# A change to a kernel

A Trainium2 kernel in raw Bass. Each change is traced through the code before it is run; then its result is given, and at the end why.

## The inputs

From the reference program:

~~~python
kernel_name = 'mk_adaln_d2_jaxref_r4_6a6db6'
~~~

The reference program's inputs, by name, type and shape:

~~~text
L0_attn_x: float32 [4, 1024, 256]
L0_attn_Wk: float32 [4, 128, 256]
L0_attn_Wq: float32 [4, 128, 256]
L0_attn_Wv: float32 [4, 128, 256]
L0_attn_W_out: float32 [256, 512]
L0_attn_b_out: float32 [256]
L0_ffn_weight: float32 [256, 256]
L0_ffn_bias: float32 [256]
L0_c: float32 [4, 256]
L0_wmod: float32 [256, 1536]
L1_attn_in_proj_w: float32 [256, 1024]
L1_attn_conv_w: float32 [512, 1, 4]
L1_attn_conv_b: float32 [512]
L1_attn_x_proj_w: float32 [512, 33]
L1_attn_dt_proj_w: float32 [1, 512]
L1_attn_dt_proj_b: float32 [512]
L1_attn_A_log: float32 [512, 16]
L1_attn_D_param: float32 [512]
L1_attn_c_proj_w: float32 [512, 256]
L1_ffn_wf: float32 [256, 256]
L1_ffn_uf: float32 [256, 256]
L1_ffn_bf: float32 [256]
L1_ffn_wi: float32 [256, 256]
L1_ffn_ui: float32 [256, 256]
L1_ffn_bi: float32 [256]
L1_ffn_wc: float32 [256, 256]
L1_ffn_uc: float32 [256, 256]
L1_ffn_bc: float32 [256]
L1_ffn_wo: float32 [256, 256]
L1_ffn_uo: float32 [256, 256]
L1_ffn_bo: float32 [256]
L1_ffn_in_c: float32 [256]
L1_c: float32 [4, 256]
L1_wmod: float32 [256, 1536]
~~~

## The kernel

This version passes the check below. Parts that the changes do not touch are left out, as marked.

~~~python
from collections import namedtuple
from contextlib import ExitStack
import concourse.bass as bass
from concourse import mybir
F32 = mybir.dt.float32
BF16 = mybir.dt.bfloat16
I32 = mybir.dt.int32
ALU = mybir.AluOpType
ACT = mybir.ActivationFunctionType
AX = mybir.AxisListType
P = 128
B, T, E = 4, 1024, 256
KE = E // P
J = T // P
HEADS = 4
DILATION = [1, 2, 4, 8]
DV = 128
NORM = DV ** -0.5
# ... lines 19 to 21 left out
BLOCK = 32
HALF = 512
EPS = 1e-5
NEG = -1e30
GATES = ["f", "i", "c", "o"]
# ... lines 27 to 33 stand in the diff
COLVECS = [(0, 0, 1), (1, 0, 1), (1, 3, 4)]
NQUANT = 9
Y, X0, X1, Y0 = 3, 5, 6, 7
LOADS = ["cin_in", "wmod1_in", "small_in", "attn_in", "rest_in", "xin", "xrow_in", "rowmod_in", "gate1_in", "dtx_in"]
# ... lines 38 to 51 stand in the diff
    due = [next(c, None) for c in chains]
    for quarter in range(4 * first, 4 * last):
        for i, c in enumerate(chains):
# ... lines 55 to 57 left out
def build(nc, d):
    with ExitStack() as ctx:
        def sb(name, shape, dt=F32):
            return ctx.enter_context(nc.sbuf_tensor(name, shape, dt))
        names = LOADS + STORES + START + ATTENTION + MAMBA + SCAN + RECURRENT + END
        S = namedtuple("S", names)(*[ctx.enter_context(nc.semaphore(n)) for n in names])
        ln = {site: LN(*[ctx.enter_context(nc.semaphore(site + "_" + n)) for n in LN._fields]) for site in SITES}
# ... lines 65 to 68 left out
        ps = ctx.enter_context(nc.psum_tensor("ps", [P, 8, HALF], F32))
# ... lines 70 to 81 left out
        bias_rows = sb("bias_rows", [P, 3, E])
# ... lines 83 to 87 left out
        neghalf, half_col = consts[:, 0:JH], consts[:, JH:JH + 1]
        modT = sb("modT", [P, 12, B])
        rowmod = sb("rowmod", [P, 4, E])
        rowmod1 = sb("rowmod1", [P, 1, E])
        gbias = sb("gbias", [P, E])
        cT = sb("cT", [P, KE, T])
        norm = {s: (sb("stats" + s, [P, JH, 6]), sb("mv" + s, [P, JH, 2]), sb("vn" + s, [P, 2, JH]), sb("rn" + s, [P, 2, JH]))
                for s in SITES}
        nblk = JH * E // BLOCK
        amax = sb("amax", [P, nblk])
        qsc = sb("qsc", [P, nblk])
        qinv = sb("qinv", [P, nblk])
        smax = sb("smax", [P, 8])
# ... lines 101 to 103 left out
        arena = sb("arena", [P, 34900])
        used = [0]
        def carve(n):
            o = used[0]
            used[0] += n
            assert used[0] <= arena.shape[1], used[0]
# ... lines 110 to 115 stand in the diff
            return a.rearrange("p (k t) -> p k t", t=TH)
        K = [carve(JH * E) for _ in range(4)]
        qT, hn2 = K[0].rearrange("p (a t) -> p a t", a=2), rows_view(K[0])
        kT, scr, hn3 = K[1].rearrange("p (a t) -> p a t", a=2), K[1], rows_view(K[1])
        hn1, vs, xd = rows_view(K[2]), K[2].rearrange("p (a g v) -> p a g v", a=2, v=P), rows_view(K[2])
        prob, tmpB = K[3].rearrange("p (a g m) -> p a g m", a=2, m=P), rows_view(K[3])
        att_flat = carve(JH * E)
# ... lines 123 to 125 left out
        hnA_flat = carve(JH * E)
        hnA, px = rows_view(hnA_flat), rows_view(hnA_flat)
# ... lines 128 to 130 left out
        tmpA = rows_view(gate_flat["f"])
        xrows = [rows_view(carve(JH * E)) for _ in range(3)]
# ... lines 133 to 152 left out
        wn, wqd, wscr = (xc_flat[:, 2 * E * i:2 * E * (i + 1)] for i in range(3))
        pxs = [[rows_view(a) for a in K[0:3]] + [px],
# ... lines 155 to 162 left out
        def two(a, q):
            return a[:, 2 * q:2 * q + 2, :]
        def two_rows(bank):
            return ps[:, bank, :].rearrange("p (j e) -> p j e", j=2)
# ... lines 167 to 188 left out
        def sp_start():
# ... lines 190 to 196 left out
            sp.dma_start(wn.rearrange("p (j e) -> p j e", e=E), d["ffn_w"]).then_inc(S.small_in, 16)
            sp.dma_start(xrows[0], half_rows(0)).then_inc(S.xrow_in, 16)
# ... lines 199 to 203 left out
            sp.dma_start(rowmod[:], mod_d[0:1, 0:4, :].broadcast_to([P, 4, E])).then_inc(S.rowmod_in, 16)
            sp.wait_ge(S.mod1_out, 16)
            sp.dma_start(rowmod1[:], mod_d[0:1, 4:5, :].broadcast_to([P, 1, E])).then_inc(S.gate1_in, 16)
        def sp_before(h):
            t = before(h)
            if h:
# ... lines 210 to 212 left out
                sp.wait_ge(S.xbias, 2 * h - 1)
                if h >= 3:
                    sp.wait_ge(S.xr_out, 16 * (h - 2))
                    sp.wait_ge(ln["ln4"].hn, 2 * (h - 2))
                sp.dma_start(xrows[h % 3], half_rows(h)).then_inc(S.xrow_in, 16)
                if h % 2 == 0:
# ... lines 219 to 228 stand in the diff
            t = after(g)
            yield t + 5
            if g < G - 2:
                sp.wait_ge(S.resA, 2 * g + 2)
                sp.dma_start(xr_d[g].rearrange("(p j) e -> p j e", j=JH), xrows[g % 3]).then_inc(S.xr_out, 16)
            if g % 2 and g < G - 1:
                sp.wait_ge(S.resA, 2 * g + 2)
# ... lines 236 to 242 stand in the diff
            if hf == 0:
                yield after(G - 2) + 8.5
                sp.wait_ge(S.z_ev, 4 * G)
                sp.wait_ge(S.res1, 2 * G)
                sp.wait_ge(S.xbias, 2 * G)
                sp.wait_ge(ln["ln3"].out, 2 * G)
                for b in range(B):
                    sp.dma_start(gates1[:, b, :], mod_d[b:b + 1, GB1, :].broadcast_to([P, E])).then_inc(fin_in[0], 16)
            else:
# ... lines 252 to 254 left out
                sp.wait_ge(S.inp, STEPS * (G - 1) + NS)
                sp.wait_ge(S.decay, 2 * STEPS * (G - 1) + 2 * NS)
            for b in range(B - 1):
                g = 2 * b + hf
                sp.wait_ge(S.px_out, 16 * (g + 1))
                sp.dma_start(pxs[hf][b], px_d[g].rearrange("(p j) e -> p j e", j=JH)).then_inc(fin_in[hf], 16)
                sp.wait_ge(S.xr_out, 16 * (g + 1))
                sp.dma_start(xrs[hf][b], xr_d[g].rearrange("(p j) e -> p j e", j=JH)).then_inc(fin_in[hf], 16)
            for b in range(B):
                yield after(G - 2 + hf) + 29.5 + b
                sp.wait_ge(S.fin_sum, 4 * hf + b + 1)
                sp.dma_start(d["out"][b, TH * hf:TH * (hf + 1), :].rearrange("(p j) e -> p j e", j=JH),
                             xrs[hf][b]).then_inc(S.out, 16)
        def sp_scan(step, quarter):
            m = step + 4
            if quarter == 0 and 0 <= m < G * STEPS:
# ... lines 271 to 275 left out
                sp.dma_start(b_at[:, m % 3, :], bc_d[h, s:s + 1, :].broadcast_to([P, TH])).then_inc(brow_in[m % 3], 16)
            m = step + 2
            if quarter == 0 and 0 <= m < G * STEPS:
# ... lines 279 to 281 left out
                sp.dma_start(c_at[:, m % 3, :], bc_d[h, NS + s:NS + s + 1, :].broadcast_to([P, TH])).then_inc(crow_in[m % 3], 16)
# ... lines 283 to 286 left out
        def pe_transposes(src, k, bank, done):
            for j in range(JH):
                x = pe.transpose(ps[:, bank, j * P:(j + 1) * P], src[:, j, k * P:(k + 1) * P], identF[:])
            x.then_inc(done, 1)
# ... lines 291 to 301 left out
        def pe_start():
# ... lines 303 to 317 left out
            pe.wait_ge(S.wq_step, NQUANT)
# ... lines 319 to 323 left out
        def pe_heads(w, a, bank, done):
# ... lines 325 to 328 left out
            x.then_inc(done, 1)
        def pe_values(a, bank):
# ... lines 331 to 335 left out
            x.then_inc(S.v_mm, 1)
        def pe_scores(a, bank):
# ... lines 338 to 342 left out
            x.then_inc(S.s_mm, 1)
# ... lines 344 to 347 left out
        def pe_op(q, bank):
            heads = {0: att[:, 0, :], 1: att[:, 1, 0:256], 2: att[:, 1, 256:384], 3: att3[:]}
            for j in (2 * q, 2 * q + 1):
                hs = {0: (0, 1, 2, 3), 1: (0,), 2: (0, 1), 3: (0,)}[j]
                for h in hs:
                    step = (4, 2, 1, 1)[h]
# ... lines 354 to 357 left out
        def pe_before(h):
# ... lines 359 to 364 left out
            pe.wait_ge(ln["ln1"].hn, 2 * h + 2)
# ... lines 366 to 373 left out
            pe.wait_ge(ln["ln1"].out, 2 * h + 2)
# ... lines 375 to 380 left out
            pe.wait_ge(S.q_ev, 2 * h + 1)
            pe.wait_ge(S.k_ev, 2 * h + 1)
            pe_scores(0, X0)
            yield t + 5
            pe_heads(wqT, 1, X1, S.q_mm)
            yield t + 5.75
            pe.wait_ge(S.q_ev, 2 * h + 2)
            pe_heads(wkT, 1, X1, S.k_mm)
            yield t + 6.5
            pe.wait_ge(S.k_ev, 2 * h + 2)
            pe_values(0, X1)
            yield t + 6.75
            pe.wait_ge(S.e_ev, 2 * h + 1)
            pe_scores(1, X0)
            yield t + 7.75
            pe.wait_ge(S.v_ev, 2 * h + 1)
            pe_attended(0, X1)
            yield t + 8.5
            pe.wait_ge(S.e_ev, 2 * h + 2)
            pe_values(1, X0)
            yield t + 9.25
            pe.wait_ge(S.v_ev, 2 * h + 2)
            pe.wait_ge(S.att_ev, 2 * h + 1)
            pe_attended(1, X1)
            yield t + 10
            pe.wait_ge(S.att_ev, 2 * h + 2)
# ... lines 407 to 420 stand in the diff
                for j in (2 * q, 2 * q + 1):
                    for k in range(KE):
                        x = pe.matmul(ps[:, X0 + q, (j % 2) * E:(j % 2 + 1) * E], hB1[:, k, j * P:(j + 1) * P],
# ... lines 424 to 435 stand in the diff
                    pe.wait_ge(ln["ln3"].out, 2 * h + 2)
                if kd >= 2:
                    pe.wait_ge(S.xc, 4 * h + kd - 1)
                for k in range(KE):
# ... lines 440 to 446 stand in the diff
                if kd != 1:
                    pe.wait_ge(S.xc, 4 * h + max(kd + 1, 3))
                x = pe.matmul(ps[0:2 * NS + 1, X0, :], xpw[:, kd, :], xc[:, kd, :], start=(kd == 0), stop=(kd == KD - 1))
            x.then_inc(S.bc_mm, 1)
        def pe_z(h, kd):
            for k in range(KE):
                x = pe.matmul(ps[:, Y0, :], inw[:, k, DI + kd * P:DI + (kd + 1) * P], hB3[:, k, :],
                              start=(k == 0), stop=(k == KE - 1))
            x.then_inc(S.z_mm, 1)
        def pe_after(g):
            t = after(g)
            if g >= 0:
                for q in range(2):
                    yield t + (1, 2.25)[q]
                    pe.wait_ge(S.gated, 4 * g + 4)
                    if q:
                        pe.wait_ge(S.cp_tmp, 2 * g + 1)
                    elif g:
                        pe.wait_ge(S.px, 2 * g)
                    else:
                        pe.wait_ge(S.z_ev, 4)
                    for j in (2 * q, 2 * q + 1):
                        for kd in range(KD):
                            x = pe.matmul(ps[:, Y0, (j % 2) * E:(j % 2 + 1) * E], y2T[:, kd, j:TH:JH], cpw[:, kd, :],
                                          start=(kd == 0), stop=(kd == KD - 1))
                    x.then_inc(S.cp_mm, 1)
            if g < G - 1:
                for kd in range(KD):
# ... lines 475 to 477 left out
                    elif g >= 0:
                        pe.wait_ge(S.cp_tmp, 2 * g + 2)
                    else:
                        pe.wait_ge(S.ffnT, 1)
                    if kd == 0:
                        pe.wait_ge(ln["ln3"].out, 2 * (g + 1) + 2)
# ... lines 484 to 487 left out
            pe.wait_ge(ln["ln4"].hn, 2 * g + 2)
            if g < G - 1:
                pe.wait_ge(S.z_ev, 4 * (g + 1) + 4)
            else:
                pe.wait_ge(S.cp_tmp, 2 * g + 2)
            pe_transposes(hnA, 0, Y0, ln["ln4"].mm)
            yield t + 8.5
            pe.wait_ge(ln["ln4"].out, 2 * g + 1)
            pe_transposes(hnA, 1, Y0, ln["ln4"].mm)
            for n in range(6):
                gate, mt = "fic"[n // 2], n % 2
# ... lines 499 to 501 left out
                else:
                    pe.wait_ge(ln["ln4"].out, 2 * g + 2)
# ... lines 504 to 515 left out
            for q in range(2):
                yield t + 26 + q
                if q:
                    pe.wait_ge(S.px, 2 * g + 1)
# ... lines 520 to 525 left out
                x.then_inc(S.px_mm, 1)
            if g >= G - 2:
# ... lines 528 to 532 left out
                else:
                    pe.wait_ge(S.fin_add, B)
# ... lines 535 to 538 left out
                x.then_inc(S.om, 1)
        def pe_scan(step, quarter):
# ... lines 541 to 544 left out
            if quarter == 0:
                if s == 0:
                    if m:
                        pe.wait_ge(S.gated, 4 * g + 2 * p)
# ... lines 549 to 563 left out
        def act_ln_rows(site, dst, src, h, j):
            L = ln[site]
            rn = norm[site][3]
            for jj in (j, j + 1):
                x = act.activation(dst[:, jj, :], src[:, jj, :], ACT.Identity, bias=rn[:, 1, jj:jj + 1], scale=rn[:, 0, jj:jj + 1])
            x.then_inc(L.hn, 1)
        def act_ln_cols(site, dst, bank, k, layer_col, b, blocks):
            if blocks:
                out, src = dst[:, k, :].rearrange("e (s n) -> e n s", n=8), ps[:, bank, :].rearrange("e (n s) -> e n s", n=8)
            else:
                out, src = dst[:, k, :].rearrange("e (p j) -> e j p", j=JH), ps[:, bank, :].rearrange("e (j p) -> e j p", j=JH)
            act.activation(out, src, ACT.Identity, bias=modT[:, layer_col + k, b:b + 1],
                           scale=modT[:, layer_col + 2 + k, b:b + 1]).then_inc(ln[site].out, 1)
        def act_start():
# ... lines 578 to 580 left out
            act.dma_start(bias_rows[:], d["bias_rows"].rearrange("(o a) e -> o a e", o=1).broadcast_to([P, 3, E])).then_inc(S.attn_in, 16)
# ... lines 582 to 589 left out
            yield before(0) + 11
            act.wait_ge(S.small_in, 48)
            act.activation(negA[:], negA[:], ACT.Exp).then_inc(S.exp_A, 1)
# ... lines 593 to 599 stand in the diff
        def act_before(h):
            t, b = before(h), h // 2
            for j in (0, 2):
# ... lines 603 to 605 left out
                act.wait_ge(ln["ln1"].nb, h + 1)
                act_ln_rows("ln1", hn1, xin, h, j)
            for k in range(KE):
                yield t + 3 + k / 4
                if h == 0:
                    act.wait_ge(S.modT, 1)
                act.wait_ge(ln["ln1"].mm, 2 * h + k + 1)
# ... lines 613 to 625 stand in the diff
                act.wait_ge(S.res1, 2 * h)
            act_exp(0, h, 0)
# ... lines 628 to 630 left out
            act.wait_ge(S.k_mm, 2 * h + 2)
            act.activation(kT[:, 1, :], ps[:, X1, :], ACT.Copy).then_inc(S.k_ev, 1)
            yield t + 7.75
            act.wait_ge(S.nmax, 2 * h + 2)
# ... lines 635 to 639 left out
            act.activation(att[:, 0, :], ps[:, X1, :], ACT.Copy).then_inc(S.att_ev, 1)
            yield t + 9.75
# ... lines 642 to 657 stand in the diff
                    act.wait_ge(S.z_mm, 4 * h)
# ... lines 659 to 665 stand in the diff
                act.activation(xb[:, kd, TAPS - 1:TAPS - 1 + TH], x, ACT.Copy)
                act.activation(x, x, ACT.Identity, bias=vec("convb", kd),
# ... lines 668 to 688 stand in the diff
                act.wait_ge(S.u, 2 * h)
# ... lines 690 to 696 stand in the diff
            for kd in range(2, KD):
                x = act.activation(dt[:, kd, :], dtx, ACT.Relu, bias=vec("dtb", kd), scale=vec("dtw", kd))
            x.then_inc(S.dt_relu, 1)
        def act_after(g):
            t = after(g)
            if g < G - 1:
                for kd in range(KD):
# ... lines 704 to 707 left out
                    act.activation(sz[:, kd, :], ps[:, Y0, :], ACT.Tanh, scale=0.5).then_inc(S.z_tanh, 1)
                    if kd == 1 and g >= 0:
                        yield from act_ln4_rows(g)
            elif g >= 0:
                yield from act_ln4_rows(g)
            if g < 0:
                return
            for k in range(KE):
                yield t + 8 + k
                act.wait_ge(ln["ln4"].mm, 2 * g + k + 1)
                act_ln_cols("ln4", hA, Y0, k, 8, g // 2, False)
            for n in range(6):
                gate, mt = "fic"[n // 2], n % 2
# ... lines 721 to 724 left out
                act.activation(gates[gate][:, mt, :], ps[:, Y0, :], ACT.Tanh, bias=vec("b" + gate, mt),
                               scale=1.0 if gate == "c" else 0.5).then_inc(S.g_ev, 1)
                if mt and gate != "c":
# ... lines 728 to 733 stand in the diff
                act.wait_ge(ln["ln4"].nb, g + 1)
                if 0 < g < G - 1:
                    act.wait_ge(S.px_out, 16 * g)
                elif g == G - 1:
                    act.wait_ge(S.fin_sum, B)
                act_ln_rows("ln4", hnA, xrows[g % 3], g, j)
        def act_final(hf):
            for b in range(B):
                yield after(G - 2 + hf) + 29 + b / 2
                n = B * hf + b
                act.wait_ge(S.fin_add, n + 1)
                act.activation(pxs[hf][b], pxs[hf][b], ACT.Tanh).then_inc(S.fin_tanh, 1)
        def act_decay(n):
            if not 0 <= n < 2 * G * STEPS:
                return
            m, q = n // 2, n % 2
            g, p, s = m // STEPS, m % STEPS // NS, m % NS
# ... lines 751 to 755 left out
            act.activation(state_bank(n), dt[:, 2 * p + q, :], ACT.Exp, scale=negA[:, 2 * p + q, s:s + 1]).then_inc(S.decay, 1)
        def act_scan(step, quarter):
            if quarter or not -1 <= step < G * STEPS:
                return
            m = step - 1
            if m >= 0:
                act.wait_ge(S.prod, m + 1)
            act_decay(2 * step + 1)
            act_decay(2 * step + 2)
# ... lines 765 to 767 left out
        def dve_stats(site, src, h):
            stats = norm[site][0]
            for j in range(JH):
                x = dve.bn_stats(stats[:, j, :], src[:, j, :])
            x.then_inc(ln[site].stats, 1)
        def dve_moments(site, h):
            L = ln[site]
            stats, mv, vn, _ = norm[site]
            dve.wait_ge(L.stats, h + 1)
            for j in range(JH):
                x = dve.bn_aggr(mv[:, j, :], stats[:, j, :])
            x.then_inc(L.aggr, 1)
# ... lines 780 to 796 stand in the diff
            yield times[2]
            dve.wait_ge(step, at + 5)
            dve.tensor_scalar(scr_, scr_, 1.0, 1.5 * 2 ** 20, ALU.max, ALU.mult).then_inc(step, 1)
# ... lines 800 to 811 stand in the diff
            dve.tensor_copy(modT[:, own, :].rearrange("p c b -> p (c b)"),
                            ps[:, bank, own.start * B:own.stop * B]).then_inc(S.modcol, 1)
            dve.wait_ge(S.modcol, n)
            for v in vectors:
                dve.tensor_scalar(modT[:, v * 4 + 2:v * 4 + 4, :], modT[:, v * 4 + 2:v * 4 + 4, :], 1.0, None,
                                  ALU.add).then_inc(S.modT, 1)
        def dve_start():
# ... lines 819 to 822 left out
            dve.wait_ge(S.ident, 1)
            dve.tensor_copy(identB[:], identF[:]).then_inc(S.masks_bf, 1)
# ... lines 825 to 831 stand in the diff
                dve.wait_ge(S.modrow_mm, n // 2 + 1)
                dve.tensor_copy(modr[:, n:n + 2, :].rearrange("b v e -> b (v e)"), ps[0:B, 2 + n // 2, :]).then_inc(S.modrow, 1)
            dve.wait_ge(S.modrow, 3)
            dve.tensor_scalar(msgn, modr, 0.0, 2.0, ALU.is_ge, ALU.mult).then_inc(S.modrow_step, 1)
            dve.wait_ge(S.modrow_step, 1)
            dve.tensor_scalar(msgn, msgn, -1.0, None, ALU.add).then_inc(S.modrow_step, 1)
            dve.wait_ge(S.modrow_step, 2)
            dve.tensor_scalar(modr[:, CB0, :], modr[:, CB0, :], 1.0, None, ALU.add).then_inc(S.modrow_step, 1)
            for v in (GA0, GB0, GA1, GB1):
                dve.tensor_tensor(modr[:, v, :], modr[:, v, :], msgn[:, v, :], ALU.mult).then_inc(S.modrow_step, 1)
            dve.wait_ge(S.modrow_step, 7)
            for v in (GA0, GB0, GA1, GB1):
                dve.scalar_tensor_tensor(modr[:, v, :], modr[:, v, :], 0.25, msgn[:, v, :], ALU.max,
                                         ALU.mult).then_inc(S.modrow_step, 1)
            yield t + 14.5
            dve.wait_ge(S.wq_mm, 1)
            dve.tensor_copy(ffnT[:].rearrange("p k e -> p (k e)"), ps[:, Y0, :]).then_inc(S.ffnT, 1)
            dve.wait_ge(S.exp_A, 1)
            dve.tensor_scalar(negA[:], negA[:], -1.0, None, ALU.mult).then_inc(S.negA, 1)
            for k in range(KE):
                dve.tensor_copy(cT[:, k, :], vec("c0", k).broadcast_to([P, T])).then_inc(S.c0, 1)
# ... lines 853 to 862 stand in the diff
            yield t + 0.25
            dve.wait_ge(S.xin, 32 * (h + 1))
            dve_stats("ln1", xin, h)
            yield t + 0.75
            dve_moments("ln1", h)
            for a in range(2):
# ... lines 869 to 877 stand in the diff
                dve.wait_ge(S.v_mm, 2 * h + a + 1)
                dve.wait_ge(S.rsum, 2 * h + a + 1)
                dve.tensor_tensor(vs[:, a, :, :], ps[:, X1 - a, :].rearrange("p (g v) -> p g v", v=P),
                                  ssum[:, 4 * a:4 * a + 4].unsqueeze(2).broadcast_to([P, 4, P]), ALU.mult).then_inc(S.v_ev, 1)
# ... lines 882 to 923 stand in the diff
                dve.tensor_copy(xb[:, :, 0:TAPS - 1], xb[:, :, TH:TH + TAPS - 1]).then_inc(S.pad, 1)
            else:
# ... lines 926 to 932 stand in the diff
                        if tap:
                            dve.wait_ge(S.conv, 12 * h + 3 * kd + tap)
# ... lines 935 to 941 stand in the diff
                        dve.wait_ge(S.u, 2 * h)
                    else:
                        dve.wait_ge(S.wq_mm, 1)
                    dve.scalar_tensor_tensor(xc[:, kd, :], xb[:, kd, 0:TH], 1.0, ps[:, X0 + kd % 2, :], ALU.add,
                                             ALU.mult).then_inc(S.xc, 1)
        def dve_z(h, kd):
            dve.wait_ge(S.z_tanh, 4 * h + kd + 1)
            dve.scalar_tensor_tensor(sz[:, kd, :], sz[:, kd, :], 1.0, ps[:, Y0, :], ALU.add, ALU.mult).then_inc(S.z_ev, 1)
        def dve_after(g):
            t = after(g)
            if g >= 0:
                xrow = xrows[g % 3]
                for q in range(2):
# ... lines 955 to 962 stand in the diff
                if g < G - 1:
                    yield t + 4.25 + kd
                    dve_z(g + 1, kd)
# ... lines 966 to 987 stand in the diff
                dve.tensor_tensor(xrs[hf][b], xrs[hf][b], pxs[hf][b], ALU.add).then_inc(S.fin_sum, 1)
        def dve_gate(m):
            g, p = m // STEPS, m % STEPS // NS
            dve.wait_ge(S.y, 2 * m + 2)
            dve.wait_ge(S.z_ev, 4 * g + 4)
            for q in range(2):
                dve.tensor_tensor(y2T[:, 2 * p + q, :], ps[:, Y + q, :], sz[:, 2 * p + q, :], ALU.mult).then_inc(S.gated, 1)
        def dve_scan(step, quarter):
            m = step
            if quarter == 2 and m % NS == 0 and 0 < m <= G * STEPS:
                dve_gate(m - 1)
            if not 0 <= m < G * STEPS:
                return
            if quarter < 2:
# ... lines 1002 to 1005 left out
                if m // STEPS % 2:
                    first = carried[:, m % STEPS, quarter:quarter + 1]
                    dve.wait_ge(S.carry, STEPS * (m // STEPS // 2) + m % STEPS + 1)
                else:
                    first = 0.0
                dve.tensor_tensor_scan(state_bank(n), state_bank(n), inp[:, m % 3, quarter, :], first, ALU.mult,
                                       ALU.add).then_inc(S.scan, 1)
            elif quarter == 2:
                dve.wait_ge(S.scan, 2 * m + 2)
                dve.wait_ge(crow_in[m % 3], 16 * (m // 3 + 1))
                if m // STEPS % 2 == 0:
                    for q, states in state_pairs(m):
                        x = dve.tensor_copy(carried[:, m % STEPS, q:q + states.shape[1]], states[:, :, TH - 1])
# ... lines 1019 to 1021 left out
                for q, states in state_pairs(m):
                    n = states.shape[1]
                    x = dve.tensor_tensor(hc[:, m % 2, q:q + n, :], states, c_at[:, m % 3:m % 3 + 1, :].broadcast_to([P, n, TH]), ALU.mult)
# ... lines 1025 to 1027 left out
            in_time(chains + [dve_final(0), dve_final(1)], dve_scan, FIRST, LAST)
        def pool_rstd(site, h):
            L = ln[site]
# ... lines 1031 to 1043 stand in the diff
            pool.memset(identF[:], 0.0).then_inc(S.ident0, 1)
            pool.memset(neghalf, -0.5).then_inc(S.consts, 1)
            pool.memset(half_col, 0.5).then_inc(S.consts, 1)
# ... lines 1047 to 1051 left out
            for step in range(3):
                pool.wait_ge(S.mask_step, 1 + 4 * step)
                for h, dil in enumerate(DILATION):
                    L = J // dil
                    mk = maskf[:, h, :].rearrange("p (b l) -> p b l", l=L)
                    pattern, base, mult = (([[-L, P // L], [-1, L]], 0, 1), ([[L, P // L], [0, L]], L - 1, -1),
                                           ([[-L, P // L], [0, L]], 0, 1))[step]
                    pool.affine_select(out=mk, in_=mk, compare_op=ALU.is_ge, fill=NEG, base=base,
                                       pattern=pattern, channel_multiplier=mult).then_inc(S.mask_step, 1)
            yield t + 6
            pool.wait_ge(S.small_in, 48)
            pool.tensor_scalar(vecs[:, VEC["D"]:VEC["D"] + 8], vecs[:, VEC["D"]:VEC["D"] + 8], 0.5, None, ALU.mult).then_inc(S.halved, 1)
            pool.wait_ge(S.rest_in, 16 * 11)
            pool.tensor_scalar(xpw[:], xpw[:], 0.5, None, ALU.mult).then_inc(S.halved, 1)
            pool.wait_ge(S.halved, 2)
            pool.tensor_scalar(xpw[:, :, 0:NS], xpw[:, :, 0:NS], 0.5, None, ALU.mult).then_inc(S.halved, 1)
            for n in range(2):
                pool.tensor_scalar(two(cpw, n), two(cpw, n), 0.5, None, ALU.mult).then_inc(S.halved, 1)
        def pool_before(h):
            t = before(h)
            xrow = xrows[h % 3]
# ... lines 1073 to 1076 left out
            yield t + (8 if h == 0 else 4)
            if h == 0:
                pool.wait_ge(S.attn_in, 80)
# ... lines 1080 to 1104 stand in the diff
            pool.wait_ge(S.g_sig, 2 * g + 1)
            if g < 2:
                pool.wait_ge(S.c0, 2)
            pool.tensor_tensor(gates["f"], gates["f"], c_of(g), ALU.mult).then_inc(S.c_f, 1)
# ... lines 1109 to 1111 left out
            pool.tensor_tensor(gates["i"], gates["i"], gates["c"], ALU.mult).then_inc(S.i_g, 1)
# ... lines 1113 to 1115 left out
            pool.tensor_tensor(c_of(g), gates["f"], gates["i"], ALU.add).then_inc(S.c_new, 1)
        def pool_final(hf):
            for b in range(B):
                yield after(G - 2 + hf) + 29.5 + b / 2
                n = B * hf + b
                x = pxs[hf][b]
                pool.wait_ge(S.fin_tanh, n + 1)
                pool.wait_ge(fin_in[0], 16 * 10)
                pool.tensor_tensor(x, x, gates1[:, b:b + 1, :].broadcast_to([P, JH, E]), ALU.mult).then_inc(S.fin_gate_pool, 1)
        def pool_scan(step, quarter):
            m = step + 2
            if quarter or not 0 <= m < G * STEPS:
# ... lines 1128 to 1134 left out
            pool.tensor_tensor(inp[:, m % 3, :, :], u[:, 2 * p:2 * p + 2, :], b_at[:, m % 3:m % 3 + 1, :].broadcast_to([P, 2, TH]),
                               ALU.mult).then_inc(S.inp, 1)
# ... lines 1137 to 1186 left out
~~~

## The check

Each version is built for the chip and then run in the instruction-level simulator with its race detector on. The run must end, and the outputs must be finite and agree with the reference within bounds. A version can fail by a data race, a semaphore race, a deadlock, NaN or inf, wrong values, a read of memory that it has not written, or a refusal by the build. The simulator fills memory that was never written with NaN and refuses most reads of bytes that still belong to an earlier tile.

## Change 1, to the kernel above

~~~diff
--- before.py
+++ after.py
@@ -27,7 +27,7 @@
 VEC = {"conv": 0, "convb": 16, "dtb": 20, "D": 24, "bf": 28, "bi": 30, "bc": 32, "c0": 34, "dtw": 36}
 G, TH, JH = 2 * B, 512, 4
 STEPS = 2 * NS
-LEAD = 4.5
+LEAD = 5.25
 FIRST, LAST = -STEPS - 8, STEPS * G + STEPS + 4
 ROWVECS = [(0, 2), (0, 3), (0, 4), (0, 5), (1, 2), (1, 5)]
 GA0, SB0, CB0, GB0, GA1, GB1 = range(6)
@@ -38,14 +38,14 @@
 STORES = ["mod0_out", "mod1_out", "px_out", "xr_out", "bc_out"]
 START = ["consts", "ident0", "ident", "mask_step", "silu_c", "modcol_mm", "modcol", "modT", "modrow_mm", "modrow",
          "modrow_step", "masks_bf", "wq_step", "wq_mm", "ffnT", "exp_A", "negA", "c0", "halved", "diagD"]
-ATTENTION = ["q_mm", "k_mm", "q_ev", "k_ev", "v_mm", "s_mm", "smax", "nmax", "e_ev", "rsum", "v_ev",
+ATTENTION = ["q_mm", "k_mm", "q_ev", "k_ev", "v_mm", "s_mm", "nmax", "e_ev", "rsum", "v_ev",
              "att_mm", "att_ev", "gbias", "xbias", "op_mm", "op_tmp", "res0", "n2a", "n2b", "q_step", "xd_mm", "xdT",
              "ffn_mm", "ffn_tmp", "res1"]
 MAMBA = ["pad", "xb_mm", "xc_init", "conv", "xc_tanh", "xc", "z_mm", "z_tanh", "z_ev", "bc_mm", "bc_sb", "dt_abs",
          "dt_relu", "sp_exp", "sp_ln", "dt_add", "u"]
 SCAN = ["decay", "carry", "inp", "scan", "prod", "dx", "y", "gated"]
 RECURRENT = ["cp_mm", "cp_tmp", "resA", "g_mm", "g_ev", "g_sig", "px_mm", "px", "c_f", "i_g", "c_new"]
-END = ["om", "fin_add", "fin_tanh", "fin_gate_pool", "fin_gate_dve", "fin_sum", "out"]
+END = ["om", "om_bias", "fin_add", "fin_tanh", "fin_gate_pool", "fin_gate_dve", "fin_sum", "out"]
 LN = namedtuple("LN", "stats aggr veps rstd nb hn mm out")
 SITES = ("ln1", "ln2", "ln3", "ln4")
 def in_time(chains, scan_part, first, last):
@@ -110,6 +110,8 @@
             return arena[:, o:o + n]
         def v32(a):
             return a.rearrange("p (n b) -> p n b", b=BLOCK)
+        def per_block(a, n):
+            return a[:, 0:n].unsqueeze(2).broadcast_to([P, n, BLOCK])
         def rows_view(a):
             return a.rearrange("p (j e) -> p j e", e=E)
         def cols_view(a):
@@ -219,10 +221,10 @@
                     sp.wait_ge(S.xbias, 2 * h)
                     sp.wait_ge(S.res1, 2 * h)
                     sp.dma_start(rowmod[:], mod_d[h // 2:h // 2 + 1, 0:4, :].broadcast_to([P, 4, E])).then_inc(S.rowmod_in, 16)
-            yield t + 30.25
+            yield t + 31
             sp.wait_ge(S.bc_sb, h + 1)
             sp.dma_start(bc_d[h], bc_sb).then_inc(S.bc_out, 16)
-            yield t + 30.5
+            yield t + 31.25
             sp.wait_ge(S.bc_out, 16 * (h + 1))
             sp.dma_start(dtx, bc_d[h, 2 * NS:2 * NS + 1, :].broadcast_to([P, TH])).then_inc(S.dtx_in, 16)
         def sp_after(g):
@@ -236,7 +238,7 @@
                 b = (g + 1) // 2
                 sp.dma_start(rowmod1[:], mod_d[b:b + 1, 4:5, :].broadcast_to([P, 1, E])).then_inc(S.gate1_in, 16)
             if g < G - 2:
-                yield t + 28.5
+                yield t + 28.75
                 sp.wait_ge(S.px, 2 * g + 2)
                 sp.dma_start(px_d[g].rearrange("(p j) e -> p j e", j=JH), px).then_inc(S.px_out, 16)
         def sp_final(hf):
@@ -407,14 +409,14 @@
             pe_op(0, X0)
             yield t + 10.5
             pe_op(1, X1)
-            yield t + 17.75
+            yield t + 18.5
             pe.wait_ge(S.q_step, NQUANT * (h + 1))
             pe.wait_ge(S.op_tmp, 2 * h + 2)
             pe_transposes(xd, 0, X0, S.xd_mm)
-            yield t + 18
+            yield t + 18.75
             pe_transposes(xd, 1, X1, S.xd_mm)
             for q in range(2):
-                yield t + 19 + q / 2
+                yield t + 19.75 + q / 2
                 if h == 0:
                     pe.wait_ge(S.ffnT, 1)
                 pe.wait_ge(S.xdT, 2 * h + 2)
@@ -424,12 +426,12 @@
                                       ffnT[:, k, :], start=(k == 0), stop=(k == KE - 1))
                 x.then_inc(S.ffn_mm, 1)
             for k in range(KE):
-                yield t + 23 + k / 4
+                yield t + 23.75 + k / 4
                 pe.wait_ge(ln["ln3"].hn, 2 * h + 2)
                 pe.wait_ge(S.ffn_tmp, 2 * h + k + 1)
                 pe_transposes(hn3, k, X0 + k, ln["ln3"].mm)
             for kd in range(KD):
-                yield t + (24.25, 24.75, 26.5, 27)[kd]
+                yield t + (25, 25.5, 27.25, 27.75)[kd]
                 if kd == 0:
                     if h == 0:
                         pe.wait_ge(S.rest_in, 16 * 11)
@@ -440,7 +442,7 @@
                     x = pe.matmul(ps[:, X0 + kd % 2, :], inw[:, k, kd * P:(kd + 1) * P], hB3[:, k, :],
                                   start=(k == 0), stop=(k == KE - 1))
                 x.then_inc(S.xb_mm, 1)
-            yield t + 29.25
+            yield t + 30
             if h == 0:
                 pe.wait_ge(S.halved, 5)
             for kd in range(KD):
@@ -593,7 +595,7 @@
         def act_exp(a, h, g0):
             for g in (g0, g0 + 1):
                 i = 4 * a + g
-                x = act.activation(prob[:, a, g, :], ps[:, X0, g * P:(g + 1) * P], ACT.Exp, bias=smax[:, i:i + 1], scale=NORM,
+                x = act.activation(prob[:, a, g, :], ps[:, X0, g * P:(g + 1) * P], ACT.Exp, bias=smax[:, i:i + 1],
                                    accum_out=ssum[:, i:i + 1])
             if g0:
                 x.then_inc(S.e_ev, 1)
@@ -613,13 +615,13 @@
                 act_ln_cols("ln1", hB1, X0 + k, k, 0, b, True)
             yield t + 4.25
             act.wait_ge(S.q_mm, 2 * h + 1)
-            act.activation(qT[:, 0, :], ps[:, X0, :], ACT.Copy).then_inc(S.q_ev, 1)
+            act.activation(qT[:, 0, :], ps[:, X0, :], ACT.Copy, scale=NORM).then_inc(S.q_ev, 1)
             yield t + 4.5
             act.wait_ge(S.k_mm, 2 * h + 1)
             act.activation(kT[:, 0, :], ps[:, X1, :], ACT.Copy).then_inc(S.k_ev, 1)
             yield t + 5.5
             act.wait_ge(S.q_mm, 2 * h + 2)
-            act.activation(qT[:, 1, :], ps[:, X1, :], ACT.Copy).then_inc(S.q_ev, 1)
+            act.activation(qT[:, 1, :], ps[:, X1, :], ACT.Copy, scale=NORM).then_inc(S.q_ev, 1)
             yield t + 5.75
             act.wait_ge(S.nmax, 2 * h + 1)
             if h:
@@ -642,16 +644,20 @@
             act.wait_ge(S.att_mm, 2 * h + 2)
             act.activation(att[:, 1, 0:384], ps[:, X1, 0:384], ACT.Copy)
             act.activation(att3[:, 0:P:2], ps[:, X1, 384:512:2], ACT.Copy).then_inc(S.att_ev, 1)
+            for j in (0, 2):
+                yield t + 13 + j / 8
+                act.wait_ge(ln["ln2"].nb, h + 1)
+                act_ln_rows("ln2", hn2, xrows[h % 3], h, j)
             for k in range(KE):
-                yield t + 18.25 + k / 4
+                yield t + 19 + k / 4
                 act.wait_ge(S.xd_mm, 2 * h + k + 1)
                 act.activation(hB1[:, k, :], ps[:, X0 + k, :], ACT.Copy).then_inc(S.xdT, 1)
             for j in (0, 2):
-                yield t + 22.25 + j / 8
+                yield t + 23 + j / 8
                 act.wait_ge(ln["ln3"].nb, h + 1)
                 act_ln_rows("ln3", hn3, xrows[h % 3], h, j)
             for k in range(KE):
-                yield t + 23.5 + k / 4
+                yield t + 24.25 + k / 4
                 if h == 0:
                     act.wait_ge(S.modT, 3)
                 else:
@@ -659,7 +665,7 @@
                 act.wait_ge(ln["ln3"].mm, 2 * h + k + 1)
                 act_ln_cols("ln3", hB3, X0 + k, k, 4, b, False)
             for kd in range(KD):
-                yield t + (24.75, 25.25, 27, 27.5)[kd]
+                yield t + (25.5, 26, 27.75, 28.25)[kd]
                 act.wait_ge(S.xb_mm, 4 * h + kd + 1)
                 act.wait_ge(S.pad, h + 1)
                 x = ps[:, X0 + kd % 2, :]
@@ -668,21 +674,21 @@
                                scale=vec("conv", kd * TAPS + TAPS - 1)).then_inc(S.xc_init, 1)
                 if kd % 2:
                     for r in (kd - 1, kd):
-                        yield t + (25.75, 26.25, 28, 28.5)[r]
+                        yield t + (26.5, 27, 28.75, 29.25)[r]
                         act.wait_ge(S.conv, 12 * h + 3 * r + 3)
                         act.activation(xb[:, r, 0:TH], ps[:, X0 + r % 2, :], ACT.Tanh, scale=0.5).then_inc(S.xc_tanh, 1)
-            yield t + 30.25
+            yield t + 31
             act.wait_ge(S.bc_mm, h + 1)
             if h:
                 act.wait_ge(S.bc_out, 16 * h)
             act.activation(bc_sb, ps[0:2 * NS + 1, X0, :], ACT.Copy).then_inc(S.bc_sb, 1)
-            yield t + 31.5
+            yield t + 32.25
             act.wait_ge(S.xc, 4 * h + 4)
             act.wait_ge(S.dtx_in, 16 * (h + 1))
             for kd in range(KD):
                 x = act.activation(xb[:, kd, 0:TH], dtx, ACT.Abs, bias=vec("dtb", kd), scale=vec("dtw", kd))
             x.then_inc(S.dt_abs, 1)
-            yield t + 31.75
+            yield t + 32.5
             act.wait_ge(S.dt_abs, h + 1)
             act.activation(xb[:, :, 0:TH], xb[:, :, 0:TH], ACT.Exp, scale=-1.0).then_inc(S.sp_exp, 1)
             if h:
@@ -690,7 +696,7 @@
             for kd in range(2):
                 x = act.activation(dt[:, kd, :], dtx, ACT.Relu, bias=vec("dtb", kd), scale=vec("dtw", kd))
             x.then_inc(S.dt_relu, 1)
-            yield t + 32.25
+            yield t + 33
             act.wait_ge(S.sp_exp, h + 1)
             act.activation(xb[:, :, 0:TH], xb[:, :, 0:TH], ACT.Ln, bias=1.0).then_inc(S.sp_ln, 1)
             yield t + STEPS + LEAD + 0.25
@@ -728,6 +734,10 @@
                     yield t + 11.5 + 2.75 * n
                     act.wait_ge(S.g_ev, 6 * g + n + 1)
                     act.activation(gates[gate], gates[gate], ACT.Identity, bias=half_col, scale=0.5).then_inc(S.g_sig, 1)
+            for q in range(2):
+                yield t + 26.5 + q
+                act.wait_ge(S.px_mm, 2 * g + q + 1)
+                act.activation(two(px, q), two_rows(Y0), ACT.Copy).then_inc(S.px, 1)
         def act_ln4_rows(g):
             for j in (0, 2):
                 yield after(g) + 5.5 + j / 8
@@ -780,17 +790,16 @@
             dve.wait_ge(L.aggr, h + 1)
             dve.tensor_scalar(vn[:, 1, :], mv[:, :, 0], -1.0, None, ALU.mult)
             dve.tensor_scalar(vn[:, 0, :], mv[:, :, 1], EPS, None, ALU.add).then_inc(L.veps, 1)
-        def dve_quantise(src, out, n, scr_, step, at, times):
+        def dve_quantise(src, out, n, scr_, step, at, times, shared=False):
             dve.tensor_reduce(amax[:, 0:n], src, AX.X, ALU.max, apply_absolute_value=True).then_inc(step, 1)
             dve.wait_ge(step, at + 1)
             dve.tensor_scalar(qsc[:, 0:n], amax[:, 0:n], 1.0 / 7.5, 1e-30, ALU.mult, ALU.max).then_inc(step, 1)
             dve.wait_ge(step, at + 2)
             dve.reciprocal(qinv[:, 0:n], qsc[:, 0:n]).then_inc(step, 1)
             yield times[0]
-            sc_b = qsc[:, 0:n].unsqueeze(2).broadcast_to([P, n, BLOCK])
-            inv_b = qinv[:, 0:n].unsqueeze(2).broadcast_to([P, n, BLOCK])
-            dve.wait_ge(step, at + 3)
-            dve.tensor_tensor(src, src, inv_b, ALU.mult).then_inc(step, 1)
+            if not shared:
+                dve.wait_ge(step, at + 3)
+                dve.tensor_tensor(src, src, per_block(qinv, n), ALU.mult).then_inc(step, 1)
             yield times[1]
             dve.wait_ge(step, at + 4)
             dve.tensor_scalar(scr_.bitcast(I32), src.bitcast(I32), 0x7F800000, None, ALU.bitwise_and).then_inc(step, 1)
@@ -800,12 +809,11 @@
             yield times[3]
             dve.wait_ge(step, at + 6)
             dve.tensor_tensor(out, src, scr_, ALU.add).then_inc(step, 1)
-            yield times[4]
-            dve.wait_ge(step, at + 7)
-            dve.tensor_tensor(out, out, scr_, ALU.subtract).then_inc(step, 1)
-            yield times[5]
-            dve.wait_ge(step, at + 8)
-            dve.tensor_tensor(out, out, sc_b, ALU.mult).then_inc(step, 1)
+            if not shared:
+                dve.wait_ge(step, at + 7)
+                dve.tensor_tensor(out, out, scr_, ALU.subtract).then_inc(step, 1)
+                dve.wait_ge(step, at + 8)
+                dve.tensor_tensor(out, out, per_block(qsc, n), ALU.mult).then_inc(step, 1)
         def dve_modulation_columns(vectors, bank, n):
             dve.wait_ge(S.modcol_mm, n)
             own = slice(vectors[0] * 4, vectors[-1] * 4 + 4)
@@ -825,7 +833,7 @@
             dve.tensor_copy(masks[:], maskf).then_inc(S.masks_bf, 1)
             yield t + 4.9
             dve.wait_ge(S.small_in, 48)
-            yield from dve_quantise(v32(wn), v32(wqd), 2 * E // BLOCK, v32(wscr), S.wq_step, 0, [t + 5] * 6)
+            yield from dve_quantise(v32(wn), v32(wqd), 2 * E // BLOCK, v32(wscr), S.wq_step, 0, [t + 5] * 4)
             yield t + 6.6
             dve_modulation_columns((1, 2), 1, 2)
             for n in range(0, len(ROWVECS), 2):
@@ -853,10 +861,8 @@
             dve.wait_ge(S.halved, 5)
             for k in range(KD):
                 dve.tensor_scalar(diagD[:, k, :], identF[:], vec("D", k), None, ALU.mult).then_inc(S.diagD, 1)
-        def dve_add_branch(gate, res, tmp, q, bank, mul_done, add_done, n):
-            dve.tensor_tensor(two(tmp, q), two_rows(bank), gate.broadcast_to([P, 2, E]), ALU.mult).then_inc(mul_done, 1)
-            dve.wait_ge(mul_done, n)
-            dve.tensor_tensor(two(res, q), two(res, q), two(tmp, q), ALU.add).then_inc(add_done, 1)
+        def dve_gate_branch(gate, tmp, q, bank, done):
+            dve.tensor_tensor(two(tmp, q), two_rows(bank), gate.broadcast_to([P, 2, E]), ALU.mult).then_inc(done, 1)
         def dve_before(h):
             t = before(h)
             xrow = xrows[h % 3]
@@ -869,9 +875,7 @@
                 yield t + (5.25, 7.5)[a]
                 dve.wait_ge(S.s_mm, 2 * h + a + 1)
                 dve.tensor_reduce(smax[:, 4 * a:4 * a + 4], ps[:, X0, :].rearrange("p (g m) -> p g m", m=P), AX.X,
-                                  ALU.max).then_inc(S.smax, 1)
-                dve.wait_ge(S.smax, 2 * h + a + 1)
-                dve.tensor_scalar(smax[:, 4 * a:4 * a + 4], smax[:, 4 * a:4 * a + 4], -NORM, None, ALU.mult).then_inc(S.nmax, 1)
+                                  ALU.max, negate=True).then_inc(S.nmax, 1)
                 yield t + (7, 9)[a]
                 dve.wait_ge(S.e_ev, 2 * h + a + 1)
                 dve.reciprocal(ssum[:, 4 * a:4 * a + 4], ssum[:, 4 * a:4 * a + 4]).then_inc(S.rsum, 1)
@@ -882,42 +886,27 @@
             for q in range(2):
                 yield t + 10.75 + q / 2
                 dve.wait_ge(S.op_mm, 2 * h + q + 1)
-                dve.wait_ge(S.xbias, 2 * h + 1)
-                dve_add_branch(rowmod[:, GA0:GA0 + 1, :], xrow, tmpB, q, X0 + q, S.op_tmp, S.res0, 2 * h + q + 1)
-            yield t + 11.75
+                dve.wait_ge(S.rowmod_in, 16 * (h // 2 + 1))
+                dve_gate_branch(rowmod[:, GA0:GA0 + 1, :], tmpB, q, X0 + q, S.op_tmp)
+            yield t + 12
             dve.wait_ge(S.res0, 2 * h + 2)
             dve_stats("ln2", xrow, h)
-            yield t + 12.25
+            yield t + 12.5
             dve_moments("ln2", h)
-            _, mv, _, rn = norm["ln2"]
-            yield t + 12.75
-            for j in range(JH):
-                x = dve.scalar_tensor_tensor(hn2[:, j, :], xrow[:, j, :], mv[:, j, 0:1], rowmod[:, CB0, :],
-                                             ALU.subtract, ALU.mult)
-            x.then_inc(S.n2a, 1)
-            for j in range(JH):
-                if j % 2 == 0:
-                    yield t + 13.25 + j / 4
-                dve.wait_ge(S.n2a, h + 1)
-                dve.wait_ge(ln["ln2"].rstd, h + 1)
-                x = dve.scalar_tensor_tensor(hn2[:, j, :], hn2[:, j, :], rn[:, 0, j:j + 1], rowmod[:, SB0, :],
-                                             ALU.mult, ALU.add)
-            x.then_inc(S.n2b, 1)
-            yield t + 14.25
+            yield t + 15
             dve.wait_ge(S.n2b, h + 1)
             yield from dve_quantise(v32(K[0]), v32(K[2]), nblk, v32(scr), S.q_step, NQUANT * h,
-                                    [t + 14.75 + i / 2 for i in range(6)])
+                                    [t + 15.5, t + 16.25, t + 16.5, t + 16.75], True)
             for q in range(2):
-                yield t + 19.75 + q / 2
+                yield t + 20.5 + q / 2
                 dve.wait_ge(S.ffn_mm, 2 * h + q + 1)
-                dve.wait_ge(S.xbias, 2 * h + 2)
-                dve_add_branch(rowmod[:, GB0:GB0 + 1, :], xrow, tmpB, q, X0 + q, S.ffn_tmp, S.res1, 2 * h + q + 1)
-            yield t + 20.75
+                dve_gate_branch(rowmod[:, GB0:GB0 + 1, :], tmpB, q, X0 + q, S.ffn_tmp)
+            yield t + 21.75
             dve.wait_ge(S.res1, 2 * h + 2)
             dve_stats("ln3", xrow, h)
-            yield t + 21.25
+            yield t + 22.25
             dve_moments("ln3", h)
-            yield t + 24
+            yield t + 24.75
             if h:
                 dve.wait_ge(S.dt_add, 2 * h)
             if h % 2:
@@ -926,7 +915,7 @@
                 dve.memset(xb[:, :, 0:TAPS - 1], 0.0).then_inc(S.pad, 1)
             for pair in range(2):
                 for kd in (2 * pair, 2 * pair + 1):
-                    yield t + (25.25, 25.75, 27.5, 28)[kd]
+                    yield t + (26, 26.5, 28.25, 28.75)[kd]
                     dve.wait_ge(S.xc_init, 4 * h + kd + 1)
                     x = ps[:, X0 + kd % 2, :]
                     for tap in range(TAPS - 1):
@@ -935,7 +924,7 @@
                         dve.scalar_tensor_tensor(x, xb[:, kd, tap:tap + TH], vec("conv", kd * TAPS + tap), x,
                                                  ALU.mult, ALU.add).then_inc(S.conv, 1)
                 for kd in (2 * pair, 2 * pair + 1):
-                    yield t + (26.25, 26.75, 28.5, 29)[kd]
+                    yield t + (27, 27.5, 29.25, 29.75)[kd]
                     dve.wait_ge(S.xc_tanh, 4 * h + kd + 1)
                     if h:
                         dve.wait_ge(S.dx, 2 * (h - 1) + kd // 2 + 1)
@@ -955,8 +944,8 @@
                     yield t + (2, 3.25)[q]
                     dve.wait_ge(S.cp_mm, 2 * g + q + 1)
                     dve.wait_ge(S.gate1_in, 16 * (g // 2 + 1))
-                    dve_add_branch(rowmod1[:], xrow, tmpA, q, Y0, S.cp_tmp, S.resA, 2 * g + q + 1)
-                yield t + 3.75
+                    dve_gate_branch(rowmod1[:], tmpA, q, Y0, S.cp_tmp)
+                yield t + 4
                 dve.wait_ge(S.resA, 2 * g + 2)
                 dve_stats("ln4", xrow, g)
             for kd in range(KD):
@@ -966,22 +955,18 @@
                 if kd == 0 and g >= 0:
                     yield t + 4.5
                     dve_moments("ln4", g)
-            if g < 0:
-                return
-            for q in range(2):
-                yield t + 26.75 + q
-                dve.wait_ge(S.px_mm, 2 * g + q + 1)
-                dve.tensor_tensor(two(px, q), two_rows(Y0), bias_rows[:, 2:3, :].broadcast_to([P, 2, E]), ALU.add).then_inc(S.px, 1)
         def dve_final(hf):
             t = after(G - 2 + hf)
+            om = ps[:, X0:X0 + 2, :].rearrange("p q (j e) -> p (q j) e", j=2)
             for b in range(B):
                 yield t + 28.5 + b / 2
                 if b == 0:
                     dve.wait_ge(fin_in[hf], 16 * (6 if hf else 10))
                     dve.wait_ge(S.om, hf + 1)
                     dve.wait_ge(S.px, 2 * (G - 2 + hf) + 2)
-                dve.tensor_tensor(pxs[hf][b], pxs[hf][b], ps[:, X0:X0 + 2, :].rearrange("p q (j e) -> p (q j) e", j=2),
-                                  ALU.add).then_inc(S.fin_add, 1)
+                    dve.tensor_tensor(om, om, bias_rows[:, 2:3, :].broadcast_to([P, JH, E]), ALU.add).then_inc(S.om_bias, 1)
+                    dve.wait_ge(S.om_bias, hf + 1)
+                dve.tensor_tensor(pxs[hf][b], pxs[hf][b], om, ALU.add).then_inc(S.fin_add, 1)
             for b in range(B):
                 yield t + 30 + b / 2
                 dve.wait_ge(S.fin_gate_pool, B * hf + b + 1)
@@ -1031,13 +1016,15 @@
             vn, rn = norm[site][2:]
             pool.wait_ge(L.veps, h + 1)
             pool.tensor_tensor(rn[:, 0, :], vn[:, 0, :], neghalf, ALU.pow).then_inc(L.rstd, 1)
-            if site != "ln2":
-                pool.wait_ge(L.rstd, h + 1)
-                pool.tensor_tensor(rn[:, 1, :], rn[:, 0, :], vn[:, 1, :], ALU.mult).then_inc(L.nb, 1)
+            pool.wait_ge(L.rstd, h + 1)
+            pool.tensor_tensor(rn[:, 1, :], rn[:, 0, :], vn[:, 1, :], ALU.mult).then_inc(L.nb, 1)
         def pool_bias_to_residual(gate, which, n, xrow):
             pool.tensor_tensor(gbias[:], rowmod[:, gate, :], bias_rows[:, which, :], ALU.mult).then_inc(S.gbias, 1)
             pool.wait_ge(S.gbias, n)
             pool.tensor_tensor(xrow, xrow, gbias[:].unsqueeze(1).broadcast_to([P, JH, E]), ALU.add).then_inc(S.xbias, 1)
+        def pool_add_branch(res, tmp, q, gated, done, n):
+            pool.wait_ge(gated, n)
+            pool.tensor_tensor(two(res, q), two(res, q), two(tmp, q), ALU.add).then_inc(done, 1)
         def pool_start():
             t = before(0)
             yield t - 1
@@ -1080,25 +1067,51 @@
             pool.wait_ge(S.rowmod_in, 16 * (h // 2 + 1))
             pool.wait_ge(S.xrow_in, 16 * (h + 1))
             pool_bias_to_residual(GA0, 0, 2 * h + 1, xrow)
-            yield t + 12.5
+            for q in range(2):
+                yield t + 11 + q / 2
+                pool.wait_ge(S.xbias, 2 * h + 1)
+                pool_add_branch(xrow, tmpB, q, S.op_tmp, S.res0, 2 * h + q + 1)
+            yield t + 12.75
             pool_rstd("ln2", h)
-            yield t + 13.25
+            yield t + 13.75
+            pool.wait_ge(ln["ln2"].hn, 2 * h + 2)
+            pool.tensor_tensor(hn2, hn2, rowmod[:, CB0:CB0 + 1, :].broadcast_to([P, JH, E]), ALU.mult).then_inc(S.n2a, 1)
+            yield t + 14.25
             pool.wait_ge(S.n2a, h + 1)
+            pool.tensor_tensor(hn2, hn2, rowmod[:, SB0:SB0 + 1, :].broadcast_to([P, JH, E]), ALU.add).then_inc(S.n2b, 1)
+            yield t + 15.5
+            src, out, at = v32(K[0]), v32(K[2]), NQUANT * h
+            pool.wait_ge(S.q_step, at + 3)
+            pool.tensor_tensor(src, src, per_block(qinv, nblk), ALU.mult).then_inc(S.q_step, 1)
+            yield t + 16
             pool_bias_to_residual(GB0, 1, 2 * h + 2, xrow)
-            yield t + 21.5
+            yield t + 17.25
+            pool.wait_ge(S.q_step, at + 7)
+            pool.tensor_tensor(out, out, v32(scr), ALU.subtract).then_inc(S.q_step, 1)
+            yield t + 17.75
+            pool.wait_ge(S.q_step, at + 8)
+            pool.tensor_tensor(out, out, per_block(qsc, nblk), ALU.mult).then_inc(S.q_step, 1)
+            for q in range(2):
+                yield t + 20.75 + q / 2
+                pool.wait_ge(S.xbias, 2 * h + 2)
+                pool_add_branch(xrow, tmpB, q, S.ffn_tmp, S.res1, 2 * h + q + 1)
+            yield t + 22.5
             pool_rstd("ln3", h)
             for p in range(2):
-                yield t + (33, STEPS + LEAD + 1)[p]
+                yield t + (33.75, STEPS + LEAD + 1)[p]
                 own = slice(2 * p, 2 * p + 2)
                 pool.wait_ge(S.sp_ln, h + 1)
                 pool.wait_ge(S.dt_relu, 2 * h + p + 1)
                 pool.tensor_tensor(dt[:, own, :], dt[:, own, :], xb[:, own, 0:TH], ALU.add).then_inc(S.dt_add, 1)
-                yield t + (33.25, STEPS + LEAD + 1.5)[p]
+                yield t + (34, STEPS + LEAD + 1.5)[p]
                 pool.wait_ge(S.dt_add, 2 * h + p + 1)
                 pool.wait_ge(S.xc, 4 * h + 4)
                 pool.tensor_tensor(u[:, own, :], dt[:, own, :], xc[:, own, :], ALU.mult).then_inc(S.u, 1)
         def pool_after(g):
             t = after(g)
+            for q in range(2):
+                yield t + (2.25, 3.5)[q]
+                pool_add_branch(xrows[g % 3], tmpA, q, S.cp_tmp, S.resA, 2 * g + q + 1)
             yield t + 4.75
             pool_rstd("ln4", g)
             yield t + 14.75
~~~

### Trace

**1. Hunks in order.**
- `LEAD` 4.5→5.25.
- Semaphore `smax` dropped, `om_bias` added.
- New helper `per_block`.
- SP, PE, ACT and DVE offsets after about t+12 move, mostly by 0.75.
- `act_exp` loses `scale=NORM`, and the two `qT` copies gain it.
- ACT gains the ln2 rows (K[0], `ln2.hn`) and the `px` copies (bank Y0).
- `dve_quantise` gets `shared`. Three of its steps move to Pool for the per-h call.
- `dve_add_branch` splits into `dve_gate_branch` (tmp) and `pool_add_branch` (residual).
- The smax reduce uses `negate=True`.
- DVE's n2a/n2b move to Pool.
- The px bias moves into `om` (banks X0, X1).
- `pool_rstd` now makes `nb` for ln2 too.

**2. Softmax.** Before: exp(NORM·s − NORM·max). Now `qT` is scaled by NORM, so PSUM holds NORM·s, and the bias is the negated max. The mask in PSUM goes from −1e30·NORM to −1e30, which still underflows to 0. `negate=True` with `ALU.max` has to negate the result for this to hold. Its name and the `nmax` increment say so, but the Trainium skill does not say. ACT waits `S.nmax, 2*h+1` and 2h+2, and there is one increment per a, so the counts match. No printed wait on `S.smax` remains. The reduce reads X0 before ACT's exp does, ordered by nmax. `smax` is overwritten in the next h only after e_ev and the later chain. ACTIVATE computes func(scale·in+bias), so a scaled Copy is legal.

**3. First residual.** Can Pool add before the gate product or the bias is complete? DVE waits `op_mm` and `rowmod_in, 16*(h//2+1)`, writes tmpB half q, and increments op_tmp to 2h+q+1. Pool waits xbias 2h+1, then `pool.wait_ge(gated, n)` with the same number, and both inputs are covered. For h=0 the values are 1, 2; for h=3, 7, 8; for h=7, 15, 16. DVE stats wait `S.res0, 2*h+2`. tmpB is rewritten by the ffn gate after that wait, and by the next h's exp after `act.wait_ge(S.res1, 2*h)`. K[3] is safe.

**4. ln2.** `pool_rstd` reads vn[:,1] and vn[:,0]. DVE writes column 1 without an increment and column 0 with `veps`, in queue order, as for the other sites. nb reaches h+1. ACT waits it, reads xrow, and writes K[0]. The earlier qT readers on PE are finished, since ACT already waited `S.att_mm, 2*h+2` and matmuls complete in program order. Two calls make `ln2.hn` 2h+2, which is what Pool waits. n2a multiplies by rowmod CB0. n2b waits `S.n2a, h+1` and adds SB0. Algebra: ((x−mean)·rstd)·CB0+SB0, unchanged. rowmod was waited for by Pool at t+4.

**5. Does GB0's bias overwrite xrow under a reader?** Pool issues it after its wait on `ln2.hn, 2*h+2`, by which point ACT's reads, DVE's stats and both res0 adds have completed. gbias from the first use was read by xbias 2h+1, already waited. The next h's gbias write follows Pool's own wait on xbias 2h+2. Both are ordered.

**6. Shared quantisation, counts for h=0.** DVE makes 1, 2, 3. Pool waits 3, scales K[0], makes 4. DVE waits 4, masks into scr, makes 5, then 6. DVE waits 6, writes K[2], makes 7. Pool waits 7 and subtracts, making 8; it waits 8 and multiplies, making 9. PE waits NQUANT·1 = 9. For h=3 the base is 27 and the end 36; for h=7, 63 and 72. Could an increment from the other engine meet a wait early? Each increment follows a wait for the preceding value, and the next h's reduce waits n2b, which lies behind PE's wait for 9(h+1) through res1. No semaphore race. The start call keeps all nine steps on DVE, and `times` has 4 entries for indices 0 to 3. Pool's operands are all in SBUF.

**7. K buffers after it.** scr=K[1] is next written as hn3 behind q_step, xd_mm, ffn and ln3.nb. qsc and qinv are rewritten in the next h, behind the same chain. rowmod is reloaded after xbias 2h and res1 2h. res1 follows ffn_tmp, hence DVE's last read, and Pool's n2b read lies further back in that chain.

**8. Second residual and resA.** ffn_tmp and res1 mirror step 3, with xbias 2h+2 waited by Pool. In `pool_after`, tmpA aliases gates f. ACT overwrites f only after ln4.out, which depends on DVE stats behind `S.resA, 2*g+2`. DVE's write of tmpA follows cp_mm, which waits S.gated 4g+4 and so lies behind the scan's last `inp`, issued on Pool after c_new of g−1. xr_out and the rowmod1 reload wait resA 2g+2. PE's reuse of banks depends on cp_tmp, still incremented when DVE finishes its PSUM read.

**9. px on ACT.** PE q=1 waits `S.px, 2*g+1`, so Y0 is never written under ACT's read. The next cp waits S.px 2g in its own index. The px buffer is hnA: its transposes on PE precede px_mm, and the DMA of g−1 was waited by ACT in ln4 rows (`px_out, 16*g`; g=6: 96, six stores). At g=7 ACT waited `fin_sum, B` there, so px of final half 0 is finished with. DVE waits `S.px` 14, then 16.

**10. Final bias.** DVE waits om hf+1, adds the bias over [P,4,256] in place (one PSUM input), and waits om_bias hf+1 before four adds. Each px lost its bias once and gains it once through om. For hf=1 PE waits `fin_add, B` before refilling X0/X1, so the bias is not added twice. bias_rows was loaded behind attn_in, which Pool waited at h=0. Lines 528-532 and 535-538, where om is formed, are left out.

**11. Queue order, could a cycle form?** In offsets from before(h): gate 10.75/11.25, Pool 11/11.5, stats 12, moments 12.5, rstd 12.75, ACT 13, n2a 13.75, n2b 14.25, reduce 15, Pool 15.5, DVE 16.25–16.75, Pool 17.25/17.75, PE 18.5, ACT 19, PE 19.75/20.25, DVE 20.5/21, Pool 20.75/21.25, stats 21.75, moments 22.25, rstd 22.5, ACT 23. Every producer is earlier. The conv part: PE 25, ACT 25.5, DVE 26, ACT 26.5, DVE 27, PE 27.25, all increasing. After-chain: PE 1, DVE 2, Pool 2.25, PE 2.25, DVE 3.25, Pool 3.5, stats 4, moments 4.5, rstd 4.75, ACT 5.5. px: PE 26, ACT 26.5, PE 27, ACT 27.5, SP 28.75. u's first half moves from 33.25 to 34. If before(h) lies STEPS+LEAD ahead of the scan, as the second-half offsets suggest, the first inp comes at STEPS+5.25−2, about 35.25 with STEPS=32. The definition is left out. No cycle shows.

**12. Weighing.** No printed line yields a fault. The riskiest new access is Pool's in-place work on K[0] and K[2] between DVE steps, closed by `pool.wait_ge(S.q_step, at + 3)` and `at + 7`. What doubt remains rests on `negate=True` and the unprinted om and buffer-alias lines. The forecast is a pass.

Verdict before the run: it passes the check (chance of passing: 86 in 100).

### Result

The version passed the check. It also gave the right result on a Trainium2 chip.

## Why change 1 passed

A near version failed with a data race:

~~~text
RaceCondition: Single-core race (core 0)
READ(arena) without proper synchronization with prior op WRITE(arena) which is Pool instruction #32, but this READ is only synchronized with Pool instructions through #31.
Prior Instruction I-8866 :  PL TensorTensor wait:S[gbias]>=1 out=[dt.float32@arena_set+12288:[[34900, 128], [1, 1024]]] in=[dt.float32@arena_set+12288:[[34900, 128], [1, 1024]], dt.float32@gbias_set:[[256, 128], [0, 4], [1, 256]]] op=AluOpType.add  update:S[xbias]++1
[cut]
~~~

From that version to this one:

~~~diff
--- before.py
+++ after.py
@@ -1070,4 +1070,5 @@
             for q in range(2):
                 yield t + 11 + q / 2
+                pool.wait_ge(S.xbias, 2 * h + 1)
                 pool_add_branch(xrow, tmpB, q, S.op_tmp, S.res0, 2 * h + q + 1)
             yield t + 12.75
~~~

The easiest place to break is the residual add that moved from DVE to Pool. The old DVE code waited `S.xbias, 2 * h + 1` before its product. The new DVE waits only for `op_mm` and `rowmod_in`, so `op_tmp` no longer implies that Pool's bias add into `xrow` has completed. `pool.wait_ge(S.xbias, 2 * h + 1)` in front of `pool_add_branch` restores that order. The second residual has its own `pool.wait_ge(S.xbias, 2 * h + 2)`.

The near version lacks only the first wait. Its message names the prior write: a Pool add with in and out at arena+12288, `wait:S[gbias]>=1`, `update:S[xbias]++1`. That is the bias add of h=0, Pool #32. The reader is cut off. It is likely the `res0` add with q=0 at h=0, ordered only through #31, likely the `gbias` product.

The deciding rule comes from the message: Pool program order is not counted as completion. The GPSIMD page states the hazard for partitions that a different core wrote. Here the bias add and the likely reader cover the same 128 partitions from the same start, so that page alone does not show harm. The near version on a chip is not run.

Other orders that the change needs are closed by printed waits, among them `q_step` at +3, +7 and +8, `ln2.hn` 2h+2, and `om_bias` hf+1.

The trace in hindsight. The forecast was right. Step 3 decided it: it pairs `op_tmp` with Pool's wait on xbias 2h+1, exactly what the near version lacks, though step 12 ranks the K[0] and K[2] hand-offs as riskier. Step 4 is false in "rowmod was waited for by Pool at t+4": the code yields `t + (8 if h == 0 else 4)`, so at h=0 it is t+8, still before n2a at t+13.75. Step 2 is false in "The mask in PSUM goes from −1e30·NORM to −1e30": the diff changes no mask line, and it is the masked term in the argument of exp that goes from −1e30·NORM to −1e30, because ACT no longer scales PSUM by NORM. The conclusion that it underflows to 0 stands. The result settles the doubt on `negate=True` and, for the check, the unprinted `om` lines. Step 11 guessed STEPS=32 and the form of `before(h)`; step 10 left `om` open.

To carry over. When an add moves from one engine to another, check that the wait for every other writer of its operands moves with it, even where that writer is an earlier instruction on the new engine, as with Pool here.
